# A change to a kernel

A Trainium2 kernel in raw Bass. Each change is traced through the code before it is run; then its result is given, and at the end why.

## The inputs

From the reference program:

~~~python
kernel_name = 'mk_flamingo_gated_d2_seqx_r4_b6da94'
~~~

The reference program's inputs, by name, type and shape:

~~~text
x: float32 [4, 512, 512]
ctx_2048: float32 [4, 512, 512]
mask_BxSxS2_ff0: float32 [4, 512, 512]
g_xattn: float32 [2]
g_ffn: float32 [2]
L0_ffn_w_r: float32 [512]
L0_ffn_b_r: float32 []
L0_ffn_w1: float32 [512, 2048]
L0_ffn_b1: float32 [2048]
L0_ffn_w2: float32 [2048, 512]
L0_ffn_b2: float32 [512]
L1_xattn_wq: float32 [512, 512]
L1_xattn_bq: float32 [512]
L1_xattn_wk: float32 [512, 512]
L1_xattn_bk: float32 [512]
L1_xattn_wv: float32 [512, 512]
L1_xattn_bv: float32 [512]
L1_xattn_wo: float32 [512, 512]
L1_xattn_bo: float32 [512]
L1_ffn_W1: float32 [2048, 512]
L1_ffn_W2: float32 [512, 2048]
~~~

## The kernel

This version passes the check below. Parts that the changes do not touch are left out, as marked.

~~~python
from contextlib import ExitStack
import concourse.bass as bass
from concourse import mybir
F32 = mybir.dt.float32
BF16 = mybir.dt.bfloat16
I32 = mybir.dt.int32
I16 = mybir.dt.int16
F32R = mybir.dt.float32r
FP8 = mybir.dt.float8e4
ALU = mybir.AluOpType
ACT = mybir.ActivationFunctionType
AX = mybir.AxisListType
P = 128
LN_EPS = 1e-5
W8_EPS = 1e-8
BIT_EPS = 1e-5
QMAX = 127.0
ROUND = 1.5 * 2.0 ** 23
# ... lines 19 to 23 left out
def rows(ap, b):
    return tiles(ap[b])
def tiles(ap):
    return ap.rearrange("(t p) c -> p t c", p=P)
class Link:
    def __init__(self, eng, semaphore, per, b):
        self.eng, self.sem, self.per, self.b, self.count = eng, semaphore, per, b, 0
    def wait(self):
        self.eng.wait_ge(self.sem, self.b * self.per + self.count)
    def __call__(self, ins):
        ins.then_inc(self.sem, 1)
        self.count += 1
        self.wait()
def layer_norm_stats(dve, link, src, stats):
    for t in range(src.shape[1]):
        dve.bn_stats(stats[:, t, :], src[:, t, :]).then_inc(link.sem, 1)
        link.count += 1
# ... lines 41 to 51 left out
    for _ in range(NEWTON_STEPS):
# ... lines 53 to 65 left out
):
    with ExitStack() as ctx:
        sh = Shared()
        C = x.shape[2]
        def sb(name, shape, dt=F32):
            return ctx.enter_context(nc.sbuf_tensor(name, shape, dt))
        sh.ident = sb("ident", [P, P])
        sh.ident_b = sb("ident_b", [P, P], BF16)
        sh.ones = sb("ones", [P, P])
        sh.gates = sb("gates", [P, 4])
        sh.w_amax = sb("w_amax", [P, 2, C // P])
        sh.w_scale = sb("w_scale", [P, 2, C // P])
        sh.w_inv = sb("w_inv", [P, 2, C // P])
        sh.psum = [ctx.enter_context(nc.psum_tensor(f"psum{i}", [P, 512], F32)) for i in range(8)]
        sh.psum_b = [t[:, :].bitcast(BF16) for t in sh.psum]
        sh.psum_i = [t[:, :].bitcast(I16) for t in sh.psum]
        sh.x_mid = [nc.dram_tensor(f"x_mid{b}_dram", (x.shape[1], C), F32, kind="Internal").ap() for b in range(x.shape[0])]
        DF = w1.shape[1]
        sh.bw1T = sb("bw1T", [P, C // P, DF], FP8)
# ... lines 85 to 90 stand in the diff
        layer1(nc, sh, ctx_in, mask, bq, bk, bv, bo, out)
def layer0(nc, sh, x, ctx_in, g_xattn, g_ffn, w_r, b_r, w1, b1, w2, b2, wq, wk, wv, wo, bw1, bw2):
    B, S, C = x.shape
    DF = w1.shape[1]
    T = S // P
    CT_ = C // P
    FT = DF // P
    PAIRS = FT // 2
    KEEP = S // 2
    JT = KEEP // P
    SIG_SCALE = float(S) ** -0.5
    assert B == CT_
    ident, ident_b, ones, gates, psum, psum_b = sh.ident, sh.ident_b, sh.ones, sh.gates, sh.psum, sh.psum_b
    gate_x0, gate_f0 = gates[:, 0:1], gates[:, 2:3]
    with ExitStack() as ctx:
        def sb(name, shape, dt=F32):
            return ctx.enter_context(nc.sbuf_tensor(name, shape, dt))
# ... lines 108 to 110 left out
        def at(name, shape, dt, offset):
            return nc.alloc_sbuf_tensor_at(name, shape, dt, offset=offset)
        def sem(name):
# ... lines 114 to 119 stand in the diff
        xnr_ff = at("xnr_ff", [P, T, XW], F32, xn_at)
        parts_at = region("parts_at", 16 * K + 128)
        xn_hi = at("xn_hi", [P, T, C], F32R, parts_at)
        xn_lo = at("xn_lo", [P, T, C], F32R, parts_at + 8 * K)
        w_in = [at(f"w_in{i}", [P, CT_, C], F32, sh.front + 8 * K * i) for i in range(4)]
        w_whole = at("w_whole", [P, 2, CT_, C], BF16, sh.front + 40 * K)
        x_sel = [at("x_sel0", [P, JT, C], F32, parts_at + 12 * K + 128), at("x_sel1", [P, JT, C], F32, x_sel1_at)]
        w1_lo_at = region("w1_lo_at", 32 * K)
        w2_at = region("w2_at", 32 * K + 128)
        ctxT_at = region("ctxT_at", 16 * K)
        sig_at = region("sig_at", 16 * K)
# ... lines 131 to 133 left out
        b1_col = sb("b1_col", [P, FT])
        b2_row = sb("b2_row", [P, C])
# ... lines 136 to 142 stand in the diff
        rstd = sb("rstd", [P, T])
        nr_a = sb("nr_a", [P, T])
        nr_b = sb("nr_b", [P, T])
        stats_r = sb("stats_r", [P, T, 6])
        mv_r = sb("mv_r", [P, T, 2])
        rstd_r = sb("rstd_r", [P, T])
        c_in = at("c_in", [P, T, C], F32, w2_at)
        c_hi = at("c_hi", [P, T, C], F32R, w2_at + 8 * K)
        c_lo = at("c_lo", [P, T, C], F32R, w2_at + 16 * K)
        xnr_first = at("xnr_first", [P, T, XW], F32, w2_at + 24 * K)
# ... lines 153 to 159 left out
        BWC = FT * C // 4
        bw_raw = at("bw_raw", [P, BWC], F32, sig_at + 8 * K)
# ... lines 162 to 164 left out
        bw_inv = sb("bw_inv", [P, 2])
        round_cols = sb("round_cols", [P, 2])
# ... lines 167 to 174 stand in the diff
        rank_i = sb("rank_i", [P, T], I32)
        token_i = sb("token_i", [P, T], I32)
# ... lines 177 to 179 left out
        sel_dram = [nc.dram_tensor(f"sel_dram{b}", (KEEP, XW), F32, kind="Internal").ap() for b in range(B)]
# ... lines 181 to 187 left out
        bw_inv_ready = sem("bw_inv_ready")
# ... lines 189 to 192 left out
        round_ready = sem("round_ready")
# ... lines 194 to 200 stand in the diff
        chain_b = sem("chain_b")
# ... lines 202 to 207 left out
        c_lo_ready = sem("c_lo_ready")
        ctxT_psum = sem("ctxT_psum")
        ctxT_hi_ready = sem("ctxT_hi_ready")
        ctxT_lo_ready = sem("ctxT_lo_ready")
        sig_psum = sem("sig_psum")
# ... lines 213 to 215 left out
        xattn_psum = sem("xattn_psum")
        x1_ready = sem("x1_ready")
# ... lines 218 to 221 left out
        xn_sel_stored = sem("xn_sel_stored")
        xn_sel_loaded = sem("xn_sel_loaded")
        xsel_psum = sem("xsel_psum")
        xsel_hi_ready = sem("xsel_hi_ready")
        xsel_lo_ready = sem("xsel_lo_ready")
        ids_ready = sem("ids_ready")
        x_sel_loaded = sem("x_sel_loaded")
        x_sel_ready = sem("x_sel_ready")
        b2_ready = sem("b2_ready")
        h_psum = sem("h_psum")
        h_ready = sem("h_ready")
        osel_psum = sem("osel_psum")
        x2_ready = sem("x2_ready")
# ... lines 235 to 241 stand in the diff
        CHAIN_B = LN_LINKS + 3 * T + 1
        FIRST_TURN = 11
        def chunk(i, k):
            if i == 0:
                return (bw_raw[:, :].rearrange("p (t c) -> p t c", t=FT // 4),
                        bw1[BWC // C * P * k:BWC // C * P * (k + 1), :].rearrange("(t p) c -> p t c", p=P))
            return bw_raw[:, :], bw2[P * k:P * (k + 1), :]
        def bwT_half(i, n):
            k, half = divmod(n, 2)
# ... lines 251 to 253 left out
        def xnr(b):
            return xnr_first if b == 0 else xnr_ff
        def sel_bank(i):
            return psum[(2, 3)[i]] if i < 2 else psum[(5, 6)[i % 2]]
        with nc.Block() as block:
            @block.gpsimd
            def _(pool):
# ... lines 261 to 272 left out
                def select(b):
                    for t in range(T):
                        pool.wait_ge(index_ready, b * T + t + 1)
# ... lines 276 to 311 stand in the diff
            @block.sync
            def _(sp):
                sp.dma_start(xres[:, 0, :, :], rows(x, 0)).then_inc(x_loaded, 16)
                sp.dma_start(c_in[:, :, :], rows(ctx_in, 0)).then_inc(c_loaded, 16)
                def next_inputs(b):
                    if b == B - 2:
                        sp.wait_ge(xnr_ready, T)
                        sp.wait_ge(x1_stored, 16)
                    sp.wait_ge(xn_lo_ready, b * T + T)
                    sp.dma_start(xres[:, (b + 1) % 3, :, :], rows(x, b + 1)).then_inc(x_loaded, 16)
                    sp.wait_ge(ctxT_psum, b * CT_ + CT_)
                    sp.wait_ge(c_lo_ready, b * T + T)
                    sp.dma_start(c_in[:, :, :], rows(ctx_in, b + 1)).then_inc(c_loaded, 16)
                def store_x1(b):
# ... lines 326 to 365 stand in the diff
                act.dma_start(gates[:, 2:4], g_ffn.partition_broadcast(P)).then_inc(gates_loaded, 16)
# ... lines 367 to 376 left out
                def sigmoid(b, n):
                    act.wait_ge(sig_psum, b * CT_ + n + 1)
                    act.activation(sig[:, n, :], psum[n][:, :], ACT.Sigmoid, scale=SIG_SCALE).then_inc(sig_ready, 1)
                    act.wait_ge(sig_ready, b * CT_ + n + 1)
                    act.copy(sig_hi[:, n, :], sig[:, n, :]).then_inc(sig_hi_ready, 1)
                def spread_scores(b, bank):
                    act.wait_ge(score_psum, b + 1)
                    act.copy(score_row[min(b, 1)][:, :], bank[:, :]).then_inc(score_row_ready, 1)
# ... lines 385 to 408 left out
                def selected_highs(b):
                    for i in range(2):
                        act.wait_ge(xsel_psum, 2 * b + i + 1)
                        act.copy(xselT_hi[b % 2][:, 2 * i:2 * i + 2, :], sel_bank(2 * b + i)[:, :]).then_inc(xsel_hi_ready, 1)
# ... lines 413 to 441 left out
                def weights(slot):
                    if slot == 0:
                        act.wait_ge(round_ready, 2)
                        load_chunk(0)
                    if 1 <= slot <= 8:
                        magnitude(slot - 1)
                    m, second = divmod(slot - FIRST_TURN, 2)
                    if 0 <= m < 8:
                        if second:
                            whole_chunk(m)
                        else:
                            if m:
                                turned_chunk(m - 1, 0)
                            round_chunk(m)
                    if 1 <= m <= 8:
                        if second:
# ... lines 458 to 488 stand in the diff
                    (l_hi, l_lo), (r_hi, r_lo) = left, right
                    pe.matmul(dst, l_hi, r_hi, start=start, stop=False)
                    pe.matmul(dst, l_hi, r_lo, start=False, stop=False)
                    return pe.matmul(dst, l_lo, r_hi, start=False, stop=stop)
                def cross_attend(b, more):
                    if b == B - 1:
                        pe.wait_ge(score_row_ready, 1)
                    for n in range(CT_):
                        for t in range(T):
                            if n == 0:
                                pe.wait_ge(xn_lo_ready, b * T + t + 1)
                                pe.wait_ge(c_lo_ready, b * T + t + 1)
                            mm = three(psum[n][:, :], [p[:, t, n * P:(n + 1) * P] for p in (xn_hi, xn_lo)],
                                       [p[:, t, :] for p in (c_hi, c_lo)], t == 0, t == T - 1)
                        mm.then_inc(sig_psum, 1)
                        if n == 0:
                            pe.wait_ge(x1_ready, b * T + 1)
# ... lines 506 to 520 left out
                def spread_scores(b, bank):
                    pe.wait_ge(score_ready, b + 1)
                    if b >= 1:
                        pe.wait_ge(x1_ready, B * T + 1)
                    for t in range(T):
                        mm = pe.transpose(bank[:, t * P:(t + 1) * P], score_b[:, t:t + 1].to_broadcast([P, P]), ident[:, :])
                    mm.then_inc(score_psum, 1)
                def turn_selected(b):
                    pe.wait_ge(xn_sel_loaded, 16 * (b + 1))
                    for i in range(2):
                        for c in range(2):
                            for j in range(JT):
                                mm = pe.transpose(sel_bank(2 * b + i)[:, KEEP * c + P * j:KEEP * c + P * (j + 1)],
                                                  xn_sel[:, j, (2 * i + c) * P:(2 * i + c + 1) * P], ident[:, :])
                        mm.then_inc(xsel_psum, 1)
                pe.wait_ge(pool_const, 8)
# ... lines 537 to 568 stand in the diff
                def turn_chunk(m, half):
# ... lines 570 to 579 left out
                def weights(slot):
                    if slot in (9, 11):
                        bw_sums((slot - 9) // 2)
                    m, half = divmod(slot - FIRST_TURN - 2, 2)
# ... lines 584 to 605 stand in the diff
                    layer_norm_stats(dve, link, xres[:, b % 3, :, :], stats)
                def normed(link, b):
# ... lines 608 to 611 left out
                    dve.tensor_scalar(neg_mean[:, :], mv[:, :, 0], -1.0, None, ALU.mult).then_inc(mean_ready, 1)
                    layer_norm_power(dve, link, mv, var, rstd, nr_a, nr_b)
                    dve.memset(primer[:, 1:2], 0.0).then_inc(rstd_ready, 1)
                def centred_lows(b):
                    for t in range(T):
                        dve.wait_ge(xn_hi_ready, b * T + t + 1)
                        dve.scalar_tensor_tensor(xn_lo[:, t, :], xres[:, b % 3, t, :], neg_mean[:, t:t + 1],
                                                 xn_hi[:, t, :].bitcast(F32), ALU.add, ALU.subtract).then_inc(xn_lo_ready, 1)
                def context_lows(b):
                    for t in range(T):
                        dve.wait_ge(c_hi_ready, b * T + t + 1)
                        dve.scalar_tensor_tensor(c_lo[:, t, :], c_in[:, t, :], rstd[:, t:t + 1],
                                                 c_hi[:, t, :].bitcast(F32), ALU.mult, ALU.subtract).then_inc(c_lo_ready, 1)
                def w1_lows(pairs):
                    dve.wait_ge(w1_hi_ready, CT_)
                    for pair in pairs:
                        cols = slice(2 * P * pair, 2 * P * (pair + 1))
                        dve.tensor_tensor(w1_lo[:, :, cols], w1_raw[:, :, cols], w1_hi[:, :, cols].bitcast(F32),
                                          ALU.subtract).then_inc(w1_lo_ready, 1)
                def sig_low(b, n):
                    dve.wait_ge(sig_hi_ready, b * CT_ + n + 1)
                    dve.tensor_tensor(sig_lo[:, n, :], sig[:, n, :], sig_hi[:, n, :].bitcast(F32),
                                      ALU.subtract).then_inc(sig_lo_ready, 1)
                def residual(b):
                    for t in range(T):
                        dve.wait_ge(xattn_psum, b * T + t + 1)
# ... lines 638 to 644 stand in the diff
                        dve.wait_ge(pool_const, 9)
                    else:
                        dve.wait_ge(xn_sel_stored, 16 * T * b)
                    dve.tensor_scalar(xnr(b)[:, :, C:XW], token[:, :].unsqueeze(2).broadcast_to([P, T, XW - C]), 0.0, None,
# ... lines 649 to 655 stand in the diff
                        dve.wait_ge(xnr_ready, b * T + t + 1)
# ... lines 657 to 666 stand in the diff
                                                      ALU.is_gt, ALU.add, accum_out=rank[:, t:t + 1]))
                        dve.tensor_copy(rank_i[:, t:t + 1], rank[:, t:t + 1]).then_inc(index_ready, 1)
                def cross_attend(b, more):
                    if more:
                        link = Link(dve, chain_a, CHAIN_A, b + 1)
                        dve.wait_ge(x_loaded, b * 16 + 32)
                        token_stats(link, b + 1)
                    if b == 1:
                        dve.wait_ge(x1_ready, T + 1)
                        route_stats(first, 0)
                    sig_low(b, 0)
                    for c in range(CT_):
                        dve.wait_ge(ctxT_hi_ready, b * CT_ + c + 1)
                        dve.tensor_tensor(ctxT_lo[:, c, :], psum[4 + c][:, :], ctxT_hi[:, c, :].bitcast(F32),
                                          ALU.subtract).then_inc(ctxT_lo_ready, 1)
# ... lines 682 to 693 left out
                    if b == 1:
                        route_norm(first, 0)
                        dve.wait_ge(consts_loaded, 64)
                        scores(first, 0)
                    if more:
                        residual(b)
                def selected_lows(b):
                    for i in range(2):
                        dve.wait_ge(xsel_hi_ready, 2 * b + i + 1)
# ... lines 703 to 726 stand in the diff
                    link(dve.tensor_reduce(bw_sum[:, i:i + 1], psum[5 + i][:, 0:4], AX.X, ALU.add))
# ... lines 728 to 753 stand in the diff
                link = Link(dve, chain_a, CHAIN_A, 0)
                first = Link(dve, chain_b, CHAIN_B, 0)
# ... lines 756 to 761 left out
                for b in range(B - 1):
                    cross_attend(b, True)
                    if b == 0:
                        dve.wait_ge(consts_loaded, 64)
                        dve.tensor_scalar(b2_row[:, :], b2_row[:, :], gate_f0, None, ALU.mult).then_inc(b2_ready, 1)
                cross_attend(B - 1, False)
# ... lines 768 to 777 stand in the diff
    T = S // P
    CT_ = C // P
    FT = DF // P
# ... lines 781 to 787 left out
    ident, ident_b, ones, psum, psum_b, psum_i = sh.ident, sh.ident_b, sh.ones, sh.psum, sh.psum_b, sh.psum_i
    gate_x1, gate_f1 = sh.gates[:, 1:2], sh.gates[:, 3:4]
    with ExitStack() as ctx:
        def sb(name, shape, dt=F32):
            return ctx.enter_context(nc.sbuf_tensor(name, shape, dt))
# ... lines 793 to 795 left out
        def at(name, shape, dt, offset):
            return nc.alloc_sbuf_tensor_at(name, shape, dt, offset=offset)
        def sem(name):
            return ctx.enter_context(nc.semaphore(name))
        K = 1024
        q4_at = region("q4_at", 32 * K)
# ... lines 802 to 824 left out
        xres = at("xres2", [P, T, C], F32, xres_at)
# ... lines 826 to 873 left out
        xnq = at("xnq", [P, T, C], F32, q4_at)
        qxqT = at("qxqT", [P, CT_, S], BF16, q4_at + 12 * K)
        hact = at("hact", [P, 3, DF], F32, arena)
# ... lines 877 to 883 stand in the diff
        bq_ready = sem("bq_ready")
        chain1 = sem("chain1")
        linear_psum = sem("linear_psum")
        linear_act_ready = sem("linear_act_ready")
        linear_dve_ready = sem("linear_dve_ready")
# ... lines 889 to 892 left out
        ctxT_psum = sem("ctxT_psum2")
# ... lines 894 to 930 left out
        h_psum = sem("h_psum2")
        h_ready = sem("h_ready2")
# ... lines 933 to 959 left out
        LN_LINKS = 2 * T + 3 + 3 * NEWTON_STEPS
# ... lines 961 to 966 left out
        with nc.Block() as block:
            @block.gpsimd
            def _(pool):
# ... lines 970 to 983 left out
            def _(sp):
# ... lines 985 to 1050 left out
            def _(act):
# ... lines 1052 to 1173 left out
            def _(pe):
                for i in range(2):
                    for c in range(CT_):
                        for t in range(CT_):
# ... lines 1178 to 1184 stand in the diff
                            mm = pe.transpose(psum[4 * i + c][:, t * P:(t + 1) * P], w[:, t, c * P:(c + 1) * P], ident[:, :])
                        mm.then_inc(linear_psum, 1)
                pe.wait_ge(linear_act_ready, CT_ + 1)
                for t in range(CT_):
                    mm = pe.transpose(psum[0][:, t * P:(t + 1) * P], sh.w_scale[:, 1, t:t + 1].to_broadcast([P, P]), ident[:, :])
# ... lines 1190 to 1197 left out
                def context(b, c_in):
                    pe.wait_ge(c_loaded, b * 16 + 16)
                    for c in range(CT_):
# ... lines 1201 to 1203 left out
                        mm.then_inc(ctxT_psum, 1)
# ... lines 1205 to 1294 left out
                def up(b, t, more=False):
                    for f in range(FQ):
                        if more and f == 2:
                            pe.wait_ge(q_scaled, (b + 2) * CT_)
                        if t >= 1:
                            pe.wait_ge(h_ready, (b * T + t - 1) * FQ + f + 1)
                        hold(psum[2 + f])
                        for c in range(CT_):
                            mm = pe.matmul(psum[2 + f][:, :], qxT[:, c, t * P:(t + 1) * P],
                                           bw1T[:, c, 512 * f:512 * f + 512], start=(c == 0), stop=(c == CT_ - 1))
                        mm.then_inc(h_psum, 1)
# ... lines 1306 to 1325 left out
                def down(b, t):
                    hold(psum[6 + t % 2])
                    for f in range(FT):
                        mm = pe.matmul(psum[6 + t % 2][:, :], hqT[:, t % 2, f, :], bw2T[:, f, :],
                                       start=(f == 0), stop=(f == FT - 1))
                    mm.then_inc(down_psum, 1)
# ... lines 1332 to 1397 left out
            def _(dve):
# ... lines 1399 to 1515 left out
                def hidden_scales(b, t, link):
                    if t == 0:
                        for f in range(FQ):
                            dve.wait_ge(h_ready, b * T * FQ + f + 1)
                            dve.tensor_reduce(h_part[:, f:f + 1], hact[:, 0, 512 * f:512 * f + 512], AX.X, ALU.max,
                                              apply_absolute_value=True).then_inc(link.sem, 1)
# ... lines 1522 to 1644 left out
    x_mid = nc.dram_tensor("x_mid_dram", shape, _mybir.dt.float32, kind="Internal").ap()
# ... lines 1646 to 1649 left out
~~~

## The check

Each version is built for the chip and then run in the instruction-level simulator with its race detector on. The run must end, and the outputs must be finite and agree with the reference within bounds. A version can fail by a data race, a semaphore race, a deadlock, NaN or inf, wrong values, a read of memory that it has not written, or a refusal by the build. The simulator fills memory that was never written with NaN and refuses most reads of bytes that still belong to an earlier tile.

## Change 1, to the kernel above

~~~diff
--- before.py
+++ after.py
@@ -85,6 +85,8 @@
         sh.bw2T = sb("bw2T", [P, DF // P, C], FP8)
         sh.bw_mean = sb("bw_mean", [P, 2])
         sh.ids = sb("ids", [P, x.shape[0], 2], I32)
+        sh.wk_loaded = ctx.enter_context(nc.semaphore("wk_loaded"))
+        sh.wv_loaded = ctx.enter_context(nc.semaphore("wv_loaded"))
         sh.x2_stored = [ctx.enter_context(nc.semaphore(f"x2_stored_{b}")) for b in range(x.shape[0])]
         sh.front = nc.sbuf_base
         layer0(nc, sh, x, ctx_in, g_xattn, g_ffn, w_r, b_r, w1, b1, w2, b2, wq, wk, wv, wo, bw1, bw2)
@@ -114,6 +116,8 @@
             return ctx.enter_context(nc.semaphore(name))
         K = 1024
         XW = C + 8
+        RING = 3
+        ORDER = [0] + [B - 1] + list(range(1, B - 1))
         xres = sb("xres", [P, 3, T, C])
         xn_at = region("xn_at", 8 * K + 128)
         x_sel1_at = region("x_sel1_at", 4 * K)
@@ -136,7 +140,9 @@
         w1_hi = sb("w1_hi", [P, CT_, DF], F32R)
         w1_raw = at("w1_raw", [P, CT_, DF], F32, w1_lo_at)
         w1_lo = at("w1_lo", [P, CT_, DF], F32R, w1_lo_at)
-        w2_sb = at("w2_sb", [P, FT, C], F32, w2_at)
+        w2_hi = at("w2_hi", [P, FT, C], F32R, w2_at)
+        w2_raw = at("w2_raw", [P, 2 * RING, C], F32, sh.front + 8 * K)
+        w2_lo = at("w2_lo", [P, 2 * RING, C], F32R, sh.front + 8 * K)
         stats = sb("stats", [P, T, 6])
         mv = sb("mv", [P, T, 2])
         var = sb("var", [P, T])
@@ -167,8 +173,10 @@
         xselT_hi = [at(f"xselT_hi{i}", [P, CT_, KEEP], F32R, (parts_at, ctxT_at)[i]) for i in range(2)]
         xselT_lo = [at(f"xselT_lo{i}", [P, CT_, KEEP], F32R, (parts_at, ctxT_at)[i] + 4 * K) for i in range(2)]
         xn_sel = at("xn_sel", [P, JT, XW], F32, parts_at + 8 * K)
-        RING = 8
-        hT = at("hT", [P, RING, KEEP], F32, sig_at)
+        h_at = (sig_at, sig_at + 4 * K, sh.front + 20 * K)
+        h_hi = [at(f"h_hi{i}", [P, 2, KEEP], F32R, h_at[i]) for i in range(RING)]
+        h_raw = [at(f"h_raw{i}", [P, 2, KEEP], F32, h_at[i] + 2 * K) for i in range(RING)]
+        h_lo = [at(f"h_lo{i}", [P, 2, KEEP], F32R, h_at[i] + 2 * K) for i in range(RING)]
         score = sb("score", [P, T])
         score_b = sb("score_b", [P, T])
         rank = sb("rank", [P, T])
@@ -194,7 +202,13 @@
         w1_loaded = sem("w1_loaded")
         w1_hi_ready = sem("w1_hi_ready")
         w1_lo_ready = sem("w1_lo_ready")
-        w2_loaded = [sem(f"w2_loaded_{i}") for i in range(4)]
+        w2_loaded = [sem(f"w2_loaded_{i}") for i in range(RING)]
+        w2_hi_ready = sem("w2_hi_ready")
+        w2_lo_ready = sem("w2_lo_ready")
+        w2_used = sem("w2_used")
+        h_hi_ready = sem("h_hi_ready")
+        h_lo_ready = sem("h_lo_ready")
+        x1_loaded = sem("x1_loaded")
         x_loaded = sem("x_loaded")
         c_loaded = sem("c_loaded")
         chain_a = sem("chain_a")
@@ -235,7 +249,8 @@
         x1_stored = sem("x1_stored")
         xnr_ready = sem("xnr_ready")
         x2_stored = sh.x2_stored
-        w_loaded = [sem(f"w_loaded_{n}") for n in ("wv", "wq", "wo", "wk")]
+        wq_loaded = sem("wq_loaded")
+        wo_loaded = sem("wo_loaded")
         chain_w = sem("chain_w")
         LN_LINKS = 2 * T + 3 + 3 * NEWTON_STEPS
         CHAIN_A = LN_LINKS
@@ -276,36 +291,48 @@
                         pool.indirect_dma_start(
                             sel_dram[b][:, :], bass.IndirectOffsetOnAxis(ap=rank_i[:, t:t + 1], axis=0),
                             xnr(b)[:, t, :], None, bounds_check=KEEP - 1, oob_is_err=False).then_inc(xn_sel_stored, 16)
-                def fetch(b):
-                    pool.wait_ge(xn_sel_loaded, 16 * (b + 1))
-                    pool.tensor_copy(sh.ids[:, b, :], xn_sel[:, :, C]).then_inc(ids_ready, 1)
-                    pool.wait_ge(ids_ready, b + 1)
+                def load_selected(k):
+                    pool.wait_ge(xn_sel_stored, 16 * T * (k + 1))
+                    if k >= 1:
+                        pool.wait_ge(xsel_psum, 2 * k)
+                        pool.wait_ge(ids_ready, k)
+                    else:
+                        pool.wait_ge(sig_psum, B * CT_)
+                    pool.dma_start(xn_sel[:, :, :], sel_dram[k].rearrange("(j p) c -> p j c", p=P)).then_inc(xn_sel_loaded, 16)
+                def fetch(k):
+                    b = ORDER[k]
+                    pool.wait_ge(xn_sel_loaded, 16 * (k + 1))
+                    pool.tensor_copy(sh.ids[:, k, :], xn_sel[:, :, C]).then_inc(ids_ready, 1)
+                    pool.wait_ge(ids_ready, k + 1)
                     pool.wait_ge(x1_stored, 16 * (b + 1))
-                    if b >= 2:
-                        pool.wait_ge(x2_stored[b - 2], 16 * JT)
+                    if k >= 2:
+                        pool.wait_ge(x2_stored[ORDER[k - 2]], 16 * JT)
                     for j in range(JT):
                         pool.indirect_dma_start(
-                            x_sel[b % 2][:, j, :], None, sh.x_mid[b][:, :],
-                            bass.IndirectOffsetOnAxis(ap=sh.ids[:, b, j:j + 1], axis=0)).then_inc(x_sel_loaded, 16)
-                    pool.wait_ge(x_sel_loaded, 16 * JT * (b + 1))
-                    if b == 0:
+                            x_sel[k % 2][:, j, :], None, sh.x_mid[b][:, :],
+                            bass.IndirectOffsetOnAxis(ap=sh.ids[:, k, j:j + 1], axis=0)).then_inc(x_sel_loaded, 16)
+                    pool.wait_ge(x_sel_loaded, 16 * JT * (k + 1))
+                    if k == 0:
                         pool.wait_ge(b2_ready, 1)
-                    pool.tensor_tensor(x_sel[b % 2][:, :, :], x_sel[b % 2][:, :, :],
+                    pool.tensor_tensor(x_sel[k % 2][:, :, :], x_sel[k % 2][:, :, :],
                                        b2_row[:, :].unsqueeze(1).broadcast_to([P, JT, C]), ALU.add).then_inc(x_sel_ready, 1)
-                def put_back(b):
+                def put_back(k):
+                    b = ORDER[k]
                     for j in range(JT):
-                        pool.wait_ge(x2_ready, b * JT + j + 1)
+                        pool.wait_ge(x2_ready, k * JT + j + 1)
                         pool.indirect_dma_start(
-                            sh.x_mid[b][:, :], bass.IndirectOffsetOnAxis(ap=sh.ids[:, b, j:j + 1], axis=0),
-                            x_sel[b % 2][:, j, :], None).then_inc(x2_stored[b], 16)
+                            sh.x_mid[b][:, :], bass.IndirectOffsetOnAxis(ap=sh.ids[:, k, j:j + 1], axis=0),
+                            x_sel[k % 2][:, j, :], None).then_inc(x2_stored[b], 16)
                 for k in range(CT_):
                     pool.wait_ge(c_loaded, 16 * (k + 1))
                     pool.dma_start(w1_raw[:, k, :], w1[k * P:(k + 1) * P, :]).then_inc(w1_loaded, 16)
                     pool.wait_ge(w1_loaded, 16 * (k + 1))
                 select(0)
+                load_selected(0)
                 fetch(0)
                 for b in range(1, B):
                     select(b)
+                    load_selected(b)
                     fetch(b)
                     put_back(b - 1)
                 put_back(B - 1)
@@ -326,40 +353,46 @@
                     sp.wait_ge(x1_ready, b * T + T + 1)
                     sp.dma_start(tiles(sh.x_mid[b]), xres[:, b % 3, :, :]).then_inc(x1_stored, 16)
                     sp.wait_ge(x1_stored, 16 * (b + 1))
-                def load_selected(b):
-                    sp.wait_ge(xn_sel_stored, 16 * T * (b + 1))
-                    if b >= 1:
-                        sp.wait_ge(xsel_psum, 2 * b)
-                        sp.wait_ge(ids_ready, b)
-                    else:
-                        sp.wait_ge(sig_psum, B * CT_)
-                    sp.dma_start(xn_sel[:, :, :], sel_dram[b].rearrange("(j p) c -> p j c", p=P)).then_inc(xn_sel_loaded, 16)
-                def load_weight(n, b):
-                    sp.wait_ge(xn_sel_stored, 16 * T * (b + 1))
-                    w = (wv, wq, wo, wk)[n]
-                    sp.dma_start(w_in[n][:, :, :], w.rearrange("(t p) c -> p t c", p=P)).then_inc(w_loaded[n], 16)
+                def load_w2(g):
+                    k, p = divmod(g, PAIRS)
+                    if g >= RING:
+                        k0, p0 = divmod(g - RING, PAIRS)
+                        if p0 == PAIRS - 1:
+                            sp.wait_ge(osel_psum, (k0 + 1) * JT)
+                        else:
+                            sp.wait_ge(w2_used, k0 * (PAIRS - 1) + p0 + 1)
+                    i = g % RING
+                    sp.dma_start(w2_raw[:, 2 * i:2 * i + 2, :], w2[2 * P * p:2 * P * (p + 1), :].rearrange("(f p) c -> p f c", p=P)
+                                 ).then_inc(w2_loaded[i], 16)
+                def load_x1(k):
+                    sp.wait_ge(xnr_ready, k * T)
+                    sp.dma_start(xres[:, 0, :, :], tiles(sh.x_mid[ORDER[k]])).then_inc(x1_loaded, 16)
+                def load_weight(n, w, loaded):
+                    sp.dma_start(w_in[n][:, :, :], w.rearrange("(t p) c -> p t c", p=P)).then_inc(loaded, 16)
                 next_inputs(0)
                 next_inputs(1)
                 store_x1(0)
                 next_inputs(2)
                 store_x1(1)
-                def load_w2(i):
-                    sp.dma_start(w2_sb[:, 4 * i:4 * i + 4, :], w2[4 * P * i:4 * P * (i + 1), :].rearrange("(f p) c -> p f c", p=P)
-                                 ).then_inc(w2_loaded[i], 16)
                 store_x1(B - 2)
-                sp.wait_ge(ctxT_psum, B * CT_)
-                sp.wait_ge(c_lo_ready, B * T)
-                load_w2(0)
-                load_selected(0)
-                for i in range(1, 4):
-                    load_w2(i)
+                for g in range(RING):
+                    load_w2(g)
                 store_x1(B - 1)
-                for b in range(1, B):
-                    load_selected(b)
-                    load_weight(b, b)
-                load_weight(0, B - 1)
-                for loaded in w_loaded:
-                    sp.wait_ge(loaded, 16)
+                for g in range(RING, B * PAIRS):
+                    load_w2(g)
+                    k, p = divmod(g, PAIRS)
+                    if p == 3 and k + 2 < B:
+                        load_x1(k + 2)
+                    if g == (B - 2) * PAIRS + 3:
+                        sp.wait_ge(xnr_ready, B * T)
+                        load_weight(0, wq, wq_loaded)
+                    if g == (B - 1) * PAIRS:
+                        sp.wait_ge(xn_sel_stored, 16 * T * B)
+                        load_weight(3, wo, wo_loaded)
+                sp.wait_ge(w2_used, (B - 1) * (PAIRS - 1) + PAIRS - 2)
+                load_weight(2, wk, sh.wk_loaded)
+                sp.wait_ge(osel_psum, B * JT)
+                load_weight(1, wv, sh.wv_loaded)
             @block.scalar
             def _(act):
                 act.dma_start(gates[:, 0:2], g_xattn.partition_broadcast(P)).then_inc(gates_loaded, 16)
@@ -458,31 +491,41 @@
                             turned_chunk(m - 1, 1)
                         elif m == 8:
                             turned_chunk(m - 1, 0)
-                def gelu(b, pair):
-                    act.wait_ge(h_psum, b * PAIRS + pair + 1)
+                def w2_high(g):
+                    act.wait_ge(w2_loaded[g % RING], 16 * (g // RING) + 16)
+                    if g == PAIRS - 2:
+                        act.wait_ge(xn_sel_stored, 16 * T)
+                    i = g % RING
+                    act.copy(w2_hi[:, 2 * g:2 * g + 2, :], w2_raw[:, 2 * i:2 * i + 2, :]).then_inc(w2_hi_ready, 1)
+                def gelu(g):
+                    act.wait_ge(h_psum, g + 1)
+                    if g == RING - 1:
+                        act.wait_ge(x1_stored, 16 * (B - 1))
                     for i in range(2):
-                        f = 2 * pair + i
-                        act.activation(hT[:, f % RING, :], psum[2 + pair % 2][:, KEEP * i:KEEP * (i + 1)],
+                        f = 2 * (g % PAIRS) + i
+                        act.activation(h_raw[g % RING][:, i, :], psum[2 + g % 2][:, KEEP * i:KEEP * (i + 1)],
                                        ACT.Gelu_apprx_tanh, bias=b1_col[:, f:f + 1]).then_inc(h_ready, 1)
+                def hidden_high(g):
+                    act.wait_ge(h_ready, 2 * g + 2)
+                    act.copy(h_hi[g % RING][:, :, :], h_raw[g % RING][:, :, :]).then_inc(h_hi_ready, 1)
                 for b in range(B - 1):
                     cross_attend(b, True)
                 cross_attend(B - 1, False)
+                for g in range(RING):
+                    w2_high(g)
                 selected_highs(0)
                 act.wait_ge(consts_loaded, 64)
-                gelu(0, 0)
-                weights(0)
-                for b in range(B):
-                    for pair in range(1, PAIRS):
-                        gelu(b, pair)
-                        if b + 1 < B and pair == 3:
-                            spread_scores(b + 1, psum[4])
-                        if pair < PAIRS - 1 or b + 1 == B:
-                            weights(b * PAIRS + pair)
-                    if b + 1 < B:
-                        selected_highs(b + 1)
-                        weights(b * PAIRS + PAIRS - 1)
-                        gelu(b + 1, 0)
-                        weights((b + 1) * PAIRS)
+                for g in range(B * PAIRS):
+                    k, p = divmod(g, PAIRS)
+                    if k + 1 < B and p == 3:
+                        spread_scores(k + 1, psum[4])
+                    gelu(g)
+                    hidden_high(g)
+                    if RING <= g < PAIRS:
+                        w2_high(g)
+                    if k + 1 < B and p == PAIRS - 1:
+                        selected_highs(k + 1)
+                    weights(g)
             @block.tensor
             def _(pe):
                 def three(dst, left, right, start, stop):
@@ -537,32 +580,37 @@
                 for b in range(B - 1):
                     cross_attend(b, True)
                 cross_attend(B - 1, False)
-                def up(b, pair):
-                    if b == 0:
-                        pe.wait_ge(w1_lo_ready, pair + 1)
+                def up(g):
+                    k, p = divmod(g, PAIRS)
+                    if k == 0:
+                        pe.wait_ge(w1_lo_ready, p + 1)
+                    if p == 0:
+                        pe.wait_ge(xsel_hi_ready, 2 * k + 2)
+                        pe.wait_ge(xsel_lo_ready, 2 * k + 2)
+                    if g >= 2:
+                        pe.wait_ge(h_ready, 2 * (g - 1))
                     for i in range(2):
-                        f = 2 * pair + i
+                        f = 2 * p + i
                         for c in range(CT_):
-                            mm = three(psum[2 + pair % 2][:, KEEP * i:KEEP * (i + 1)],
-                                       [p[:, c, f * P:(f + 1) * P] for p in (w1_hi, w1_lo)],
-                                       [p[b % 2][:, c, :] for p in (xselT_hi, xselT_lo)], c == 0, c == CT_ - 1)
+                            mm = three(psum[2 + g % 2][:, KEEP * i:KEEP * (i + 1)],
+                                       [w[:, c, f * P:(f + 1) * P] for w in (w1_hi, w1_lo)],
+                                       [x[k % 2][:, c, :] for x in (xselT_hi, xselT_lo)], c == 0, c == CT_ - 1)
                     mm.then_inc(h_psum, 1)
-                def down(b, pair):
-                    pe.wait_ge(h_ready, b * FT + 2 * pair + 2)
-                    if pair == 0 and b:
-                        pe.wait_ge(x2_ready, b * JT)
-                    if b == 0 and pair % 2 == 0:
-                        pe.wait_ge(w2_loaded[pair // 2], 16)
-                    for f in (2 * pair, 2 * pair + 1):
+                def down(g):
+                    k, p = divmod(g, PAIRS)
+                    pe.wait_ge(h_lo_ready, g + 1)
+                    pe.wait_ge(w2_lo_ready, g + 1)
+                    if p == 0 and k:
+                        pe.wait_ge(x2_ready, k * JT)
+                    for i in range(2):
+                        f = 2 * p + i
                         for j in range(JT):
-                            mm = pe.matmul(psum[j][:, :], hT[:, f % RING, j * P:(j + 1) * P], w2_sb[:, f, :],
-                                           start=(f == 0), stop=(f == FT - 1))
+                            mm = three(psum[j][:, :], [h[g % RING][:, i, j * P:(j + 1) * P] for h in (h_hi, h_lo)],
+                                       [w2_hi[:, f, :], w2_lo[:, 2 * (g % RING) + i, :]], f == 0, f == FT - 1)
                             if f == FT - 1:
                                 mm.then_inc(osel_psum, 1)
-                def first_up(b):
-                    pe.wait_ge(xsel_hi_ready, 2 * b + 2)
-                    pe.wait_ge(xsel_lo_ready, 2 * b + 2)
-                    up(b, 0)
+                    if p < PAIRS - 1:
+                        mm.then_inc(w2_used, 1)
                 def bw_sums(i):
                     pe.wait_ge(magnitude_ready, 4 * i + 4)
                     pe.matmul(psum[5 + i][:, 0:4], ones[:, :], bw_part[:, i, :], start=True, stop=True).then_inc(bw_sum_psum, 1)
@@ -584,22 +632,20 @@
                     if 0 <= m < 8:
                         turn_chunk(m, half)
                 turn_selected(0)
-                first_up(0)
-                for b in range(B):
-                    for pair in range(1, PAIRS):
-                        up(b, pair)
-                        if b + 1 < B and pair == PAIRS - 1:
-                            if b == 1:
-                                pe.wait_ge(bw_inv_ready, 2)
-                            turn_selected(b + 1)
-                        weights(b * PAIRS + pair)
-                        down(b, pair - 1)
-                        if b + 1 < B and pair == 3:
-                            spread_scores(b + 1, psum[4])
-                    down(b, PAIRS - 1)
-                    if b + 1 < B:
-                        first_up(b + 1)
-                        weights((b + 1) * PAIRS)
+                for g in range(B * PAIRS):
+                    k, p = divmod(g, PAIRS)
+                    up(g)
+                    if k + 1 < B and p == PAIRS - 1:
+                        if k == 1:
+                            pe.wait_ge(bw_inv_ready, 2)
+                        turn_selected(k + 1)
+                    weights(g)
+                    if g >= 2:
+                        down(g - 2)
+                    if k + 1 < B and p == 2:
+                        spread_scores(k + 1, psum[4])
+                down(B * PAIRS - 2)
+                down(B * PAIRS - 1)
             @block.vector
             def _(dve):
                 def token_stats(link, b):
@@ -638,7 +684,11 @@
                         dve.scalar_tensor_tensor(xres[:, b % 3, t, :], psum[4 + t][:, :], gate_x0, xres[:, b % 3, t, :],
                                                  ALU.mult, ALU.add).then_inc(x1_ready, 1)
                 def route_stats(link, b):
-                    layer_norm_stats(dve, link, xres[:, b % 3, :, :], stats_r)
+                    if b == 1:
+                        dve.wait_ge(x1_ready, B * T + 1)
+                    if b >= 2:
+                        dve.wait_ge(x1_loaded, 16 * (b - 1))
+                    layer_norm_stats(dve, link, xres[:, 0, :, :], stats_r)
                 def route_norm(link, b):
                     layer_norm_root(dve, link, stats_r, mv_r, var, rstd_r, nr_a, nr_b)
                     if b == 0:
@@ -649,7 +699,7 @@
                                       ALU.add).then_inc(link.sem, 1)
                     link.count += 1
                     for t in range(T):
-                        dve.tensor_scalar(xnr(b)[:, t, 0:C], xres[:, b % 3, t, :], mv_r[:, t, 0:1], rstd_r[:, t:t + 1],
+                        dve.tensor_scalar(xnr(b)[:, t, 0:C], xres[:, 0, t, :], mv_r[:, t, 0:1], rstd_r[:, t:t + 1],
                                           ALU.subtract, ALU.mult).then_inc(xnr_ready, 1)
                 def scores(link, b):
                     for t in range(T):
@@ -657,10 +707,10 @@
                         link(dve.tensor_tensor_reduce(rank_a[min(b, 1)][:, :], xnr(b)[:, t, 0:C], w_r_row[:, :], 1.0, 0.0, ALU.mult, ALU.add,
                                                       score[:, t:t + 1]))
                     dve.tensor_scalar(score_b[:, :], score[:, :], b_r_col[:, 0:1], None, ALU.add).then_inc(score_ready, 1)
-                def ranks(link, b):
+                def ranks(link, b, rows=range(T)):
                     dve.wait_ge(score_row_ready, b + 1)
                     dve.wait_ge(score_ready, b + 1)
-                    for t in range(T):
+                    for t in rows:
                         link(dve.scalar_tensor_tensor(rank_a[min(b, 1)][:, :], score_row[min(b, 1)][:, :], score_b[:, t:t + 1], earlier[:, t, :],
                                                       ALU.is_equal, ALU.mult))
                         link(dve.scalar_tensor_tensor(rank_a[min(b, 1)][:, :], score_row[min(b, 1)][:, :], score_b[:, t:t + 1], rank_a[min(b, 1)][:, :],
@@ -703,24 +753,36 @@
                         dve.tensor_tensor(xselT_lo[b % 2][:, 2 * i:2 * i + 2, :], sel_bank(2 * b + i)[:, :],
                                           xselT_hi[b % 2][:, 2 * i:2 * i + 2, :].bitcast(F32),
                                           ALU.subtract).then_inc(xsel_lo_ready, 1)
-                def whole_weights():
-                    link = Link(dve, chain_w, 0, 0)
-                    dve.wait_ge(x_sel_ready, B)
-                    for i in range(2):
-                        w = w_in[1 + i]
-                        dve.wait_ge(w_loaded[1 + i], 16)
-                        link(dve.tensor_reduce(sh.w_amax[:, i, :], w[:, :, :], AX.X, ALU.max, apply_absolute_value=True))
-                        link(dve.tensor_scalar(sh.w_scale[:, i, :], sh.w_amax[:, i, :], 1.0 / QMAX, W8_EPS,
-                                               ALU.mult, ALU.max))
-                        link(dve.reciprocal(sh.w_inv[:, i, :], sh.w_scale[:, i, :]))
-                        for t in range(CT_):
-                            dve.tensor_scalar(w[:, t, :], w[:, t, :], sh.w_inv[:, i, t:t + 1], ROUND,
-                                              ALU.mult, ALU.add).then_inc(link.sem, 1)
-                            link.count += 1
-                        link.wait()
-                        if i == 0:
-                            dve.wait_ge(x2_stored[B - 2], 16 * JT)
-                        link(dve.tensor_scalar(w_whole[:, i, :, :], w[:, :, :], -ROUND, None, ALU.add))
+                wq_w, wo_w = w_in[0], w_in[3]
+                def weight_scales(i, link):
+                    dve.wait_ge((wq_loaded, wo_loaded)[i], 16)
+                    link(dve.tensor_reduce(sh.w_amax[:, i, :], (wq_w, wo_w)[i][:, :, :], AX.X, ALU.max, apply_absolute_value=True))
+                    link(dve.tensor_scalar(sh.w_scale[:, i, :], sh.w_amax[:, i, :], 1.0 / QMAX, W8_EPS,
+                                           ALU.mult, ALU.max))
+                    link(dve.reciprocal(sh.w_inv[:, i, :], sh.w_scale[:, i, :]))
+                def round_weights(i, link):
+                    w = (wq_w, wo_w)[i]
+                    for t in range(CT_):
+                        dve.tensor_scalar(w[:, t, :], w[:, t, :], sh.w_inv[:, i, t:t + 1], ROUND,
+                                          ALU.mult, ALU.add).then_inc(link.sem, 1)
+                        link.count += 1
+                def whole_weights(i, link):
+                    link.wait()
+                    if i == 0:
+                        dve.wait_ge(x_sel_ready, B)
+                        dve.wait_ge(x2_stored[ORDER[B - 2]], 16 * JT)
+                    link(dve.tensor_scalar(w_whole[:, i, :, :], (wq_w, wo_w)[i][:, :, :], -ROUND, None, ALU.add))
+                def w2_low(g):
+                    i = g % RING
+                    dve.wait_ge(w2_loaded[i], 16 * (g // RING) + 16)
+                    dve.wait_ge(w2_hi_ready, min(g + 1, PAIRS))
+                    f = 2 * (g % PAIRS)
+                    dve.tensor_tensor(w2_lo[:, 2 * i:2 * i + 2, :], w2_raw[:, 2 * i:2 * i + 2, :],
+                                      w2_hi[:, f:f + 2, :].bitcast(F32), ALU.subtract).then_inc(w2_lo_ready, 1)
+                def hidden_low(g):
+                    dve.wait_ge(h_hi_ready, g + 1)
+                    dve.tensor_tensor(h_lo[g % RING][:, :, :], h_raw[g % RING][:, :, :],
+                                      h_hi[g % RING][:, :, :].bitcast(F32), ALU.subtract).then_inc(h_lo_ready, 1)
                 def bw_unit(i):
                     link = Link(dve, chain_bw, 2, i)
                     dve.wait_ge(bw_sum_psum, i + 1)
@@ -728,26 +790,48 @@
                     link(dve.tensor_scalar(sh.bw_mean[:, i:i + 1], bw_sum[:, i:i + 1], 1.0 / (DF * C), BIT_EPS,
                                            ALU.mult, ALU.max))
                     dve.reciprocal(bw_inv[:, i:i + 1], sh.bw_mean[:, i:i + 1]).then_inc(bw_inv_ready, 1)
-                def feed_forward(b, more):
-                    if more:
-                        link = Link(dve, chain_b, CHAIN_B, b + 1)
-                        route_stats(link, b + 1)
-                        route_norm(link, b + 1)
-                        scores(link, b + 1)
-                        if b == 1:
+                def put_together(k):
+                    dve.wait_ge(x_sel_ready, k + 1)
+                    for j in range(JT):
+                        dve.wait_ge(osel_psum, k * JT + j + 1)
+                        dve.scalar_tensor_tensor(x_sel[k % 2][:, j, :], psum[j][:, :], gate_f0, x_sel[k % 2][:, j, :],
+                                                 ALU.mult, ALU.add).then_inc(x2_ready, 1)
+                def route_next(k, p, link):
+                    n = k + 1
+                    if p == 0:
+                        if n == 1:
+                            route_stats(link, n)
+                        route_norm(link, n)
+                    elif p == 1:
+                        scores(link, n)
+                        if k == 0:
+                            w1_lows(range(4, 6))
+                        if k == 1:
                             bw_unit(0)
-                        ranks(link, b + 1)
+                    elif p == 2 and k == 0:
+                        w1_lows(range(6, PAIRS))
+                    elif p == 3:
+                        ranks(link, n, range(2))
+                    elif p == 4:
+                        ranks(link, n, range(2, T))
                         assert link.count == CHAIN_B
-                        if b == 1:
+                        if k == 1:
                             bw_unit(1)
-                        selected_lows(b + 1)
-                    else:
-                        whole_weights()
-                    dve.wait_ge(x_sel_ready, b + 1)
-                    for j in range(JT):
-                        dve.wait_ge(osel_psum, b * JT + j + 1)
-                        dve.scalar_tensor_tensor(x_sel[b % 2][:, j, :], psum[j][:, :], gate_f0, x_sel[b % 2][:, j, :],
-                                                 ALU.mult, ALU.add).then_inc(x2_ready, 1)
+                    elif p == PAIRS - 1:
+                        selected_lows(n)
+                def round_next(p, link):
+                    if p == 0:
+                        weight_scales(0, link)
+                    elif p == 1:
+                        round_weights(0, link)
+                    elif p == 2:
+                        weight_scales(1, link)
+                    elif p == 3:
+                        whole_weights(0, link)
+                    elif p == 4:
+                        round_weights(1, link)
+                    elif p == 5:
+                        whole_weights(1, link)
                 dve.memset(primer[:, 0:1], 0.0).then_inc(x1_ready, 1)
                 dve.memset(round_cols[:, 0:1], ROUND).then_inc(round_ready, 1)
                 dve.memset(round_cols[:, 1:2], -ROUND).then_inc(round_ready, 1)
@@ -768,10 +852,27 @@
                 assert first.count == CHAIN_B
                 selected_lows(0)
                 residual(B - 1)
-                w1_lows(range(4, PAIRS))
-                for b in range(B - 1):
-                    feed_forward(b, True)
-                feed_forward(B - 1, False)
+                link = Link(dve, chain_b, CHAIN_B, 1)
+                for g in range(B * PAIRS):
+                    k, p = divmod(g, PAIRS)
+                    hidden_low(g)
+                    if g == 0:
+                        for early in range(RING):
+                            w2_low(early)
+                    if k and p == 1:
+                        put_together(k - 1)
+                    if k + 1 < B:
+                        route_next(k, p, link)
+                        if p == PAIRS - 1 and k + 2 < B:
+                            link = Link(dve, chain_b, CHAIN_B, k + 2)
+                            route_stats(link, k + 2)
+                        elif p == PAIRS - 1:
+                            link = Link(dve, chain_w, 0, 0)
+                    else:
+                        round_next(p, link)
+                    if g >= RING:
+                        w2_low(g)
+                put_together(B - 1)
 def layer1(nc, sh, ctx_in, mask, bq, bk, bv, bo, out):
     B, S, C = ctx_in.shape
     DF = sh.bw1T.shape[2]
@@ -877,7 +978,7 @@
         hqT = at("hqT", [P, 2, FT, P], BF16, arena + 24 * K)
         def by_tile(parts):
             return [parts[:, c, :] for c in range(CT_)]
-        wv_in, wq_in, wo_in, wk_in = [at(f"w_in2{i}", [P, CT_, C], F32, q4_at + 8 * K * i) for i in range(4)]
+        _, wv_in, wk_in, _ = [at(f"w_in2{i}", [P, CT_, C], F32, q4_at + 8 * K * i) for i in range(4)]
         w_whole = at("w_whole2", [P, 2, CT_, C], BF16, q4_at + 40 * K)
         bias_cols_loaded = sem("bias_cols_loaded")
         bias_rows_loaded = sem("bias_rows_loaded")
@@ -1178,7 +1279,9 @@
                             mm = pe.transpose(psum_b[4 * i + c][:, t * P:(t + 1) * P], w_whole[:, i, t, c * P:(c + 1) * P],
                                               ident_b[:, :])
                         mm.then_inc(linear_psum, 1)
-                for i, (w, ready) in enumerate(((wk_in, linear_act_ready), (wv_in, linear_dve_ready))):
+                for i, (w, loaded, ready) in enumerate(((wk_in, sh.wk_loaded, linear_act_ready),
+                                                        (wv_in, sh.wv_loaded, linear_dve_ready))):
+                    pe.wait_ge(loaded, 16)
                     for c in range(CT_):
                         pe.wait_ge(ready, c + 1)
                         for t in range(CT_):
~~~

### Trace

1. The hunks in order.
 - Shared: `wk_loaded`, `wv_loaded`.
 - Layer 0 names: `RING = 3`, `ORDER`, `w2_hi` over `w2_at`, `w2_raw`/`w2_lo` at `sh.front + 8K`, three hidden slots `h_hi`/`h_raw`/`h_lo`.
 - Semaphores for w2, hidden parts, `x1_loaded`, `wq_loaded`, `wo_loaded`.
 - Pool: takes over `load_selected`; `fetch`/`put_back` go by turn k, tensor `ORDER[k]`.
 - SP: streams w2, reloads x1 into `xres[:, 0]`, loads four weights.
 - Activation: `w2_high`, `gelu(g)`, `hidden_high`.
 - PE: `up(g)`, `down(g - 2)` in three products.
 - Vector: routing cut into pieces, `w2_low`, `hidden_low`, `put_together`, `round_next`.
 - Layer 1: wv at index 1, wk at index 2, and two waits.

2. Sizes. Banks `psum[4 + t]`, `CT_` and the eight chunks give C = S = 512, B = T = 4, KEEP = 256, JT = 2, FT = 16, PAIRS = 8. ORDER = [0, 3, 1, 2]. `xres` holds 24K; being the first printed `sb`, it stands at the front: slots 0-8K, 8-16K, 16-24K. `w2_raw` is 6 x 2K = 12K at 8-20K; hidden slot 2 is 2K + 2K at 20-24K. Slots 0 and 1 fill `sig_at` 0-8K, below `bw_raw` at +8K. `w2_hi` is 32K in a region of 32K + 128. No new plain `sb` appears, so space does not grow.

3. Does the first w2 load overwrite live x1? `load_w2(0..2)` follows `store_x1(B - 2)`, which ends in `wait_ge(x1_stored, 48)`. Slots 1 and 2 are stored by then, and later routing reads only slot 0. Hidden slot 2 is first written by `gelu(2)` after `wait_ge(x1_stored, 16 * (B - 1))` = 48. Closed.

4. SP lost its waits on `ctxT_psum` and `c_lo_ready`; is `c_in`/`c_hi` safe under `w2_hi`? Writers are now Activation copies. `sigmoid(3, 3)` waited for `sig_psum` 16, and the PE waits for `c_lo_ready` before those products, so the context reads by PE and Vector have finished. The other context transposes and Activation's wait on them are in left-out lines. Pairs 6 and 7 land on `xnr_first` (24K up) after `xn_sel_stored` 64; its score reads precede the ranks that release the scatters.

5. Routing in the new order. Turn 1 uses tensor 3, and 3 % 3 = 0; `route_stats` waits for `x1_ready` 17. Turns 2 and 3 are loaded at SP g = 3 and g = 11 after `xnr_ready` 8 and 12, so slot 0's readers are done. Vector reads them at g = 7 and 15 behind `x1_loaded` 16 and 32. The store of tensor 3 is waited before SP reaches g = 3. `put_back(2)` writes `x_mid[1]` only after Vector g = 25, long after that reload. Closed.

6. The w2 ring. Load g = 3 waits `w2_used` 1; g = 10 follows pair 7 and waits `osel_psum` 2; g = 11 follows pair 8 and waits `w2_used` 1·7 + 0 + 1 = 8; g = 31 follows pair 28 and waits 21 + 4 + 1 = 26. Vector waits `w2_loaded[i]` at 16(g // 3) + 16, matching one load per slot turn. `w2_hi_ready` is asked for min(g + 1, 8); eight copies exist. In-place subtraction waits for the high copy that reads the raw data.

7. Hidden ring. `gelu(3)` overwrites what `down(0)` reads. It waits `h_psum` 4; PE issues `down(0)` at g = 2 before `up(3)`, and the Trainium skill (TensorE page) says matmuls start and complete in program order. `hidden_low(g)` waits `h_hi_ready` g + 1. `up(g)` waits `h_ready` 2(g − 1), exactly the two activations that drain its bank from g − 2; at g = 31 that is 60.

8. Is there a cycle? At g = 9 PE does `up(9)`, `bw_sums(0)`, `down(7)`; Vector does `hidden_low(9)`, then `put_together(0)` waiting `osel_psum` 1 and 2, then `bw_unit(0)`. `up(9)` needs only gelu(7), and `down(7)` needs low parts from g = 7. `down(8)` at PE g = 10 needs `x2_ready` 2, given at Vector g = 9. `w1_lows` run at g = 1 and 2, before `up(4)` needs 5 and `up(6)` needs 7. Scores at Vector g = 1 serve PE's spread at g = 2, and Activation copies at g = 3 before Vector's ranks there. None goes backwards.

9. Pool queue: select(1), load(1), fetch(1), put_back(0), select(2). put_back(0) needs Vector g = 9; select(2) needs ranks at 11 and 12; `turn_selected(2)` comes at PE g = 15. For turn 3: put_back(1) needs g = 17, select(3) ranks at 19 and 20, turn at 23. fetch(2) waits `x2_stored[0]` 32 from the earlier put_back(0). No cycle. `xn_sel` is reloaded after `xsel_psum` 2k and `ids_ready` k.

10. Banks. Turns 1-3 use 5 and 6; `bw_sums` at 9 and 11 follows `up(8)`, which waited for both selected copies. `turn_selected(2)` keeps `bw_inv_ready` 2. Down owns 0 and 1, up 2 and 3, spread 4.

11. Chain counts. `CHAIN_B` = LN_LINKS + 13: one token link, four scores, and two per tile in ranks. The split `range(2)`, `range(2, T)` keeps that total; statistics moved early are counted on the new Link. Weight chains wait on their running count.

12. Weights. wq fills 0-8K after `xnr_ready` 16. wo fills 24-32K over `xnr_ff` after `xn_sel_stored` 256. wk fills 16-24K after `w2_used` 27: pairs up to g = 29, the last user of ring slot 2 in both rings. wv fills 8-16K after `osel_psum` 8. `w_whole` at 40-48K covers `xselT_lo[0]` and `xn_sel`; at Vector g = 27 and 29 their PE readers finished by g = 23, and `x_sel_ready` 4 covers Pool.

13. Layer 1 reads index 1 and 2 after waits of 16 on shared semaphores. `x_sel[1]` is now read last by `x2_stored[2]`, not `[3]`; which wait guards layer 1's first write there, and over 8-24K, is in left-out lines. The printed lines show no failure.

14. All printed paths close. The riskiest access is the late wk load over ring slot 2, closed by `sp.wait_ge(w2_used, (B - 1) * (PAIRS - 1) + PAIRS - 2)`; the remaining doubt is a race at the layer boundary. The forecast is a pass.

Verdict before the run: it passes the check (chance of passing: 77 in 100).

### Result

The version passed the check. It also gave the right result on a Trainium2 chip.

## Why change 1 passed

A near version failed with a data race:

~~~text
RaceCondition: Single-core race (core 0)
READ(xres) without proper synchronization with prior op WRITE(xres) which is DVE instruction #221, but this READ is only synchronized with DVE instructions through #220.
Prior Instruction I-3275 : DVE TensorScalarPtr wait:S[xattn_psum]>=13 out=[dt.float32@xres_set:[[6144, 128], [1, 512]]] in=[dt.float32@psum4_set:[[512, 128], [1, 512]], dt.float32@gates_set:[[4, 128], [1, 1]], dt.float32@xres_set:[[6144, 128], [1, 512]]] op0=AluOpType.mult reverse0=False op1=AluOpType.add reverse1=False apply_transpose=False is_tensor_scalar_addr=False is_scalar_tensor_tensor=True is_tensor_tensor_scan=False negate_second_output=False  update:S[x1_ready]++1
[cut]
~~~

From that version to this one:

~~~diff
--- before.py
+++ after.py
@@ -685,4 +685,6 @@
                                                  ALU.mult, ALU.add).then_inc(x1_ready, 1)
                 def route_stats(link, b):
+                    if b == 1:
+                        dve.wait_ge(x1_ready, B * T + 1)
                     if b >= 2:
                         dve.wait_ge(x1_loaded, 16 * (b - 1))
~~~

The place most easily broken is the new order of tensors. `ORDER` puts tensor 3 second, and `route_stats` for n = 1 now reads `xres[:, 0, :, :]`, the slot (3 % 3 = 0) that `residual(B - 1)` has written on the same Vector queue shortly before. Before the change, turn 1 read slot 1, written much earlier.

The line that keeps it right is `dve.wait_ge(x1_ready, B * T + 1)`. The primer memset gives 1 and the four residuals give 16, so 17 means that all of tensor 3's x1 has landed.

The near version lacked only this wait. Its message names the writer: a DVE instruction waiting for `xattn_psum` >= 13, which is `residual(3)`, t = 0 (3·4 + 0 + 1), updating `x1_ready`. The reader is cut off; it is likely the first `bn_stats` of `route_stats` at g = 0. `hidden_low(0)` and three `w2_low` calls stand between, but none waits on `x1_ready`.

With that reader, and with the wait in `route_stats` as the whole repair, the rule is: program order on DVE does not count as synchronization for the race detector. The Trainium skill's VectorE page also says that the DRAIN does not make a same-engine read-after-write safe, though one intervening op removed the stale read in its measurement. The near version on a chip: not run.

The trace in hindsight. The forecast was right. Step 5 touches the deciding place: tensor 3 in slot 0, and "`route_stats` waits for `x1_ready` 17". It does not say that the writer is on the same engine or that this needs a semaphore, and step 14 ranks the wk load as the riskiest access instead.

The counts in steps 5 to 12 recompute, among them 26 for w2 load 31, 60 for `up(31)` and 27 for wk.

Step 2's and step 12's placement rests on unprinted `region` lines and on `xres` coming first. Steps 4 and 13 rest on left-out waits. The pass settles the open layer-boundary doubt for the checker; the separate chip run gave the right result.

To carry over. When a change reorders which tensor is processed next, check whether the new first read follows its write on the same Vector queue, and that a wait reaches the writer's last increment.
